# A change to a kernel

A Trainium2 kernel in raw Bass. Each change is traced through the code before it is run; then its result is given, and at the end why.

## The inputs

From the reference program:

~~~python
kernel_name = 'mk_conv_preact_d2_conv_nchw512_r4_bf2af3'
~~~

The reference program's inputs, by name, type and shape:

~~~text
x: float32 [8, 128, 16, 16]
L0_conv_sin: float32 [256, 16]
L0_conv_cos: float32 [256, 16]
L0_conv_w_qkvo: float32 [512, 128]
L0_conv_b_qkvo: float32 [512]
L0_conv_w_lepe: float32 [128, 1, 5, 5]
L0_conv_b_lepe: float32 [128]
L0_conv_w_proj: float32 [128, 128]
L0_conv_b_proj: float32 [128]
L1_conv_norm_w: float32 [128]
L1_conv_norm_b: float32 [128]
L1_conv_W_in: float32 [128, 32]
L1_conv_conv_w: float32 [64, 1, 4]
L1_conv_conv_b: float32 [64]
L1_conv_W_x: float32 [34, 64]
L1_conv_W_dt: float32 [64, 2]
L1_conv_b_dt: float32 [64]
L1_conv_A_log: float32 [64, 16]
L1_conv_D: float32 [64]
L1_conv_W_out: float32 [32, 64]
L1_conv_proj_w: float32 [128, 128]
L1_conv_proj_b: float32 [128]
L1_conv_skip_scale: float32 [1]
~~~

## The kernel

This version passes the check below. Parts that the changes do not touch are left out, as marked.

~~~python
from contextlib import ExitStack
import concourse.bass as bass
from concourse import mybir
F32 = mybir.dt.float32
BF16 = mybir.dt.bfloat16
ALU = mybir.AluOpType
ACT = mybir.ActivationFunctionType
AX_X = mybir.AxisListType.X
P = 128
B, C, H, W = 8, 128, 16, 16
T = H * W
HEADS, HD = 8, 16
Q, CM = 4, 32
DI, DS, DCONV, DTR = 64, 16, 4, 2
GROUPS, DD = 8, 8
KS, PAD = 5, 2
WP = W + 2 * PAD
PATCH = ((0, 0), (0, 1), (0, 3), (1, 3))
PLACES = ((0, 0), (0, 1), (1, -1), (1, 1), (2, 0), (3, -1), (3, 1), (4, 0))
# ... lines 20 to 26 stand in the diff
        out[name] = (at, width)
        at += width
    return out, at
W0, W0_COLS = columns([("wqkvo", 4 * C), ("bqkvo", 4), ("wlepe", Q * ROUNDS), ("blepe", 1), ("wproj", C),
                       ("bproj", 1), ("cos", T), ("sin", T)])
W1, W1_COLS = columns([("lnw", 1), ("lnb", 1), ("wxp", DI), ("wz", DI), ("convw", DI), ("convb", 1),
                       ("wBC", 2 * 2 * DS), ("wdt_in", P), ("wdt_out", P), ("bdt", 1), ("alog", GROUPS), ("D", 1),
                       ("wout", 2 * P), ("pw", C), ("pb", 1), ("skip", 1)])
CC, CC_COLS = columns([("group", P), ("eps", 1), ("ident", P), ("head", P), ("headq", P), ("rot", P), ("groupsum", P),
                       ("center", P), ("mean", P), ("half", P), ("zeps", 1), ("pick", 4 * P), ("place", P),
                       ("ident32", CM)])
def block_kernel(nc, x, w0, w1, cc, out):
    with ExitStack() as ctx:
        def sb(name, shape, dt=F32):
            return ctx.enter_context(nc.sbuf_tensor(name, shape, dt))
        sems = {}
        def S(name):
            if name not in sems:
                sems[name] = ctx.enter_context(nc.semaphore(name))
            return sems[name]
        X = sb("X", [P, B, T])
        W0s, W1s, CCs = sb("W0s", [P, W0_COLS]), sb("W1s", [P, W1_COLS]), sb("CCs", [P, CC_COLS])
        gst, gmv, gin = sb("gst", [P, B, 6]), sb("gmv", [P, B, 2]), sb("gin", [P, B, 2])
        gavg, gnv, gln, grs, gsq = (sb(n, [P, B, w]) for n, w in
                                    (("gavg", 2), ("gnv", 1), ("gln", 1), ("grs", 1), ("gsq", 1)))
        wpatch = sb("wpatch", [P, Q * ROUNDS, CM])
        wtap = sb("wtap", [P, DI])
        wdt = sb("wdt", [P, P])
        negA0, negA = sb("negA0", [P, GROUPS]), sb("negA", [P, GROUPS])
# ... lines 56 to 62 stand in the diff
            ("qsum", 1), ("Mq", P), ("nmx", 1), ("Ex", T), ("sumE", 1), ("rE", 1), ("ksum", 1), ("Mk", P)))
        vS, oS = sb("vS", [P, T]), [sb(f"oS_{j}", [P, T]) for j in range(2)]
        vpad = sb("vpad", [P, WP * WP + SHIFTS[-1]])
        V4 = sb("V4", [P, Q, WP * WP])
# ... lines 67 to 69 left out
        KVT, KVM = sb("KVT", [P, 4, P]), [sb(f"KVM_{j}", [P, P]) for j in range(2)]
# ... lines 71 to 73 left out
        xg, sq, lr, rr, xl = (sb(n, [P, T]) for n in ("xg", "sq", "lr", "rr", "xl"))
        XN = [sb(f"XN_{j}", [P, DCONV - 1 + T]) for j in range(2)]
        XN4 = sb("XN4", [P, Q, T])
        xk = [sb(f"xk_{j}", [P, T]) for j in range(2)]
# ... lines 78 to 97 stand in the diff
            for tile, table in ((W0s, W0), (W1s, W1), (CCs, CC)):
                if name in table:
                    a, w = table[name]
                    n = w if n is None else n
                    return tile[0:rows, a + i:a + i + n]
        def wait(eng, name, count):
            if not isinstance(count, int) or count > 0:
                eng.wait_ge(S(name), count)
        def begin(chain, b, j, at=0):
            steps = chain(b, j)
# ... lines 108 to 112 left out
        def periods(eng, chains, start, unit, finish):
            weights, front, mid, tail, back = chains
            def run(works, last):
                for s in range(last):
                    segment(works, s)
            def period(b, j, ahead=3, behind=True):
                works = []
                if behind:
                    works.append(begin(back, b - 1, 1 - j))
                if ahead > 0:
                    works.append(begin(tail, b + 1, 1 - j))
                if ahead > 1:
                    works.append(begin(mid, b + 2, j))
                if ahead > 2:
                    works.append(begin(front, b + 3, 1 - j))
                for g in range(GROUPS):
                    seg = iter(range(SIDES * g, SIDES * (g + 1)))
                    unit(b, j, g, lambda: segment(works, next(seg)), ahead > 0)
            f, m, t, w = PROLOGUE
            run([begin(tail, 0, 0, t[0]), begin(mid, 0, 0, m[0]), begin(mid, 1, 1, m[1]), begin(front, 0, 0, f[0]),
                 begin(front, 1, 1, f[1]), begin(front, 2, 0, f[2]), begin(weights, 0, 0, w[0])], 5 * SEGMENTS)
            start()
            period(0, 0, behind=False)
            with eng.Fori(0, (B - 4) // 2) as pair:
                period(2 * pair + 1, 1)
                period(2 * pair + 2, 0)
            for left in (2, 1, 0):
                period(B - 1 - left, (B - 1 - left) % 2, ahead=left)
            finish()
            run([begin(back, B - 1, 1)], SEGMENTS)
        SIDES = 4
        SEGMENTS = SIDES * GROUPS
        IDLE = 100 * SEGMENTS
        PROLOGUE = ((18, 48, 88), (48, 88), (90,), (29,))
        LAG = 1
# ... lines 148 to 153 stand in the diff
        block = ctx.enter_context(nc.Block())
        @block.sync
        def _(sp):
            sp.dma_start(X[:, 0:1, :], x_dram[:, 0:1, :]).then_inc(S("x0_loaded"), 16)
            cc_first = CC["ident"][0]
            sp.dma_start(CCs[:, 0:cc_first], cc[:, 0:cc_first]).then_inc(S("group_loaded"), 16)
            cc_split = CC["pick"][0]
            sp.dma_start(CCs[:, cc_first:cc_split], cc[:, cc_first:cc_split]).then_inc(S("cc_loaded"), 16)
            sp.dma_start(X[:, 1:, :], x_dram[:, 1:, :]).then_inc(S("x_loaded"), 16)
# ... lines 163 to 172 stand in the diff
                                 v_dram[:, off:off + WP * WP].rearrange("(q c) n -> c q n", q=Q)).then_inc(
                                     S("v_shifted"), 16)
            def mid(b, j):
                yield 24
                sp.wait_ge(S("xn_ready"), b + 1)
                sp.dma_start(xn_dram, XN[j][:]).then_inc(S("xn_out"), 16)
                yield 24
                sp.wait_ge(S("xn_out"), 16 * (b + 1))
                for k in range(DCONV):
# ... lines 182 to 213 stand in the diff
            mm = nc.tensor.matmul
            def setup():
                pe.wait_ge(S("group_loaded"), 16)
                averages(0, 0, 1, F0)
                pe.wait_ge(S("cc_loaded"), 16)
                pe.wait_ge(S("wqkvo_loaded"), 16)
            def averages(k, lo, hi, bank):
                pe.wait_ge(S("gin_ready"), k + 1)
                mm(bank[:, 0:2 * (hi - lo)], wt("group"), gin[:, lo:hi, :].rearrange("p b s -> p (b s)"),
# ... lines 223 to 237 stand in the diff
                yield 1
                pe.wait_ge(S("xg0_ready"), b + 1)
                wait(pe, "kvm_ready", b)
                for i in range(2):
                    last = mm(F0[:, T * i:T * i + T], wt("wqkvo", C * i, C), xg0[:], start=True, stop=True)
                last.then_inc(S("qk_done"), 1)
                yield 8
                pe.wait_ge(S("qk_act"), 2 * b + 2)
                for i in range(2):
                    last = mm(F0[:, T * i:T * i + T], wt("wqkvo", C * (2 + i), C), xg0[:], start=True, stop=True)
                last.then_inc(S("vo_done"), 1)
# ... lines 249 to 252 left out
                mm(F0[:, 0:T], Mq[:], kraw[:], start=True, stop=True).then_inc(S("eff_done"), 1)
                yield 19
                pe.wait_ge(S("kk_ready"), b + 1)
                mm(F0[:], wt("rot"), flat(QK[:]), start=True, stop=True).then_inc(S("rot_done"), 1)
# ... lines 257 to 259 left out
                mm(F0[:, 0:T], Mk[:], QK[:, 0, :], start=True, stop=True).then_inc(S("den_done"), 1)
# ... lines 261 to 263 left out
                for blk in range(2):
                    nc.tensor.transpose(F0[:, P * blk:P * blk + P], QKR[j][:, 1, P * blk:P * blk + P], wt("ident"))
                    last = nc.tensor.transpose(F0[:, 2 * P + P * blk:3 * P + P * blk], vS[:, P * blk:P * blk + P],
                                               wt("ident"))
                last.then_inc(S("kvT_done"), 1)
                yield 30
                pe.wait_ge(S("kvT_ready"), b + 1)
                for blk in range(2):
                    last = mm(F0[:, 0:P], KVT[:, blk, :], KVT[:, 2 + blk, :], start=(blk == 0), stop=(blk == 1))
                last.then_inc(S("kv_done"), 1)
            def mid(b, j):
                for n, (dy, dx) in enumerate(PLACES):
                    yield (0, 0, 4, 5, 6, 6, 7, 7)[n]
                    if n == 0:
                        pe.wait_ge(S("weights_ready"), 1)
                        pe.wait_ge(S("v_shifted"), 16 * len(SHIFTS) * (b + 1))
                        wait(pe, "xl_ready", b)
                    at = dy * WP + dx
                    for q in range(Q):
                        img = V4[:, q, at:at + H * WP].rearrange("p (h w) -> p h w", h=H)
                        last = mm(F1[CM * q:CM * q + CM, 0:T], wpatch[:, ROUNDS * q + n, :],
                                  img[:, :, 0:W],
                                  start=(n == 0), stop=(n == ROUNDS - 1))
                last.then_inc(S("lepe_done"), 1)
# ... lines 288 to 290 left out
                mm(F1[:, T:2 * T], KVM[j][:], QKR[j][:, 0, :], start=True, stop=True).then_inc(S("res_done"), 1)
                yield 12
                pe.wait_ge(S("u3_ready"), b + 1)
                mm(F1[:, 0:T], wt("wproj"), u3[:], start=True, stop=True).then_inc(S("proj_done"), 1)
                yield 15
                pe.wait_ge(S("gi_ready"), b + 1)
                mm(F1[:, T:T + 2], wt("groupsum"), gi[:], start=True, stop=True).then_inc(S("g2_done"), 1)
                yield 19
                pe.wait_ge(S("xg_ready"), b + 1)
                mm(F1[:, 0:T], wt("center"), xg[:], start=True, stop=True).then_inc(S("xc_done"), 1)
                yield 20
                pe.wait_ge(S("sq_ready"), b + 1)
                mm(F1[:, T:2 * T], wt("mean"), sq[:], start=True, stop=True).then_inc(S("var_done"), 1)
            def quarters(half):
                return XN4[:].rearrange("p (a h) t -> p a h t", h=2)[:, :, half, :]
            def tail(b, j):
# ... lines 307 to 312 stand in the diff
                yield 5
                pe.wait_ge(S("xs_ready"), b + 1)
                for kg in range(2):
                    for i in range(Q):
                        half, qq = divmod(i, 2)
                        last = mm(F2[CM * i:CM * i + CM, T * kg:T * kg + T], wt("wz", CM * kg, CM),
# ... lines 319 to 325 stand in the diff
                pe.wait_ge(S("abs_ready"), b + 1)
                mm(F2[0:2 * 2 * DS, :], wt("wBC"), flat(xs[j][:]), start=True, stop=True).then_inc(S("bc_done"), 1)
            def back(b, j):
# ... lines 329 to 352 stand in the diff
                pe.wait_ge(S("hc_ready"), GROUPS * b + g + 1)
                if g == 0:
                    wait(pe, "y2_ready", b)
                kg = g // 4
                if g % 4 == 0:
                    for i in range(Q):
                        half, qq = divmod(i, 2)
                        mm(Y[CM * i:CM * i + CM, T * kg:T * kg + T], dsel[:, 2 * half + kg, :], xs[j][:, qq, :],
                           start=True, stop=False)
                for i in range(Q):
                    last = mm(Y[CM * i:CM * i + CM, T * kg:T * kg + T], wt("place", CM * (g % 4), CM),
# ... lines 364 to 394 stand in the diff
            setup()
            periods(pe, (weights, front, mid, tail, back), start, unit, finish)
        @block.scalar
        def _(act):
            af = nc.scalar.activation
# ... lines 400 to 410 left out
            def deviations(k, lo, hi):
                act.wait_ge(S("gnv_ready"), k + 1)
                af(gln[:, lo:hi, :], gnv[:, lo:hi, :], ACT.Ln, bias=wt("eps"), scale=-1.0).then_inc(S("gln_ready"), 1)
                act.wait_ge(S("gln_ready"), k + 1)
                af(grs[:, lo:hi, :], gln[:, lo:hi, :], ACT.Exp, scale=-0.5).then_inc(S("grs_ready"), 1)
            def front(b, j):
                yield 2
                act.wait_ge(S("qk_done"), b + 1)
                for i in range(2):
                    bias, src = wt("bqkvo", i, 1), F0[:, T * i:T * i + T]
                    af(e_qk[:, i, :], src, ACT.Exp, bias=bias)
                    af(r_qk[:, i, :], src, ACT.Relu, bias=bias).then_inc(S("qk_act"), 1)
                yield 8
                act.wait_ge(S("q_ready"), b + 1)
                af(Mq[:], wt("headq"), ACT.Copy, scale=qsum[:]).then_inc(S("mq_ready"), 1)
                yield 10
                act.wait_ge(S("vo_done"), b + 1)
                wait(act, "lepe_done", b)
                af(vpad[:, 0:WP * WP].rearrange("p (h w) -> p h w", h=WP)[:, PAD:PAD + H, PAD:PAD + W],
                   F0[:, 0:T].rearrange("p (h w) -> p h w", h=H),
                   ACT.Identity, bias=wt("bqkvo", 2, 1)).then_inc(S("vpad_ready"), 1)
# ... lines 432 to 451 left out
                nc.scalar.copy(flat(KVT[:]), F0[:]).then_inc(S("kvT_ready"), 1)
            def mid(b, j):
                yield 13
                act.wait_ge(S("x1_ready"), b + 1)
                af(x1sq[:].unsqueeze(1), X[:, bass.ds(b, 1), :], ACT.Square, accum_out=gi[:, 1:2]).then_inc(
# ... lines 457 to 459 left out
                af(lnv[:], nv[:], ACT.Ln, bias=wt("eps"), scale=-1.0).then_inc(S("lnv_ready"), 1)
                yield 16
                act.wait_ge(S("lnv_ready"), b + 1)
                af(rs[:], lnv[:], ACT.Exp, scale=-0.5).then_inc(S("rs_ready"), 1)
                yield 18
                act.wait_ge(S("xc_done"), b + 1)
                af(sq[:], F1[:, 0:T], ACT.Square).then_inc(S("sq_ready"), 1)
                yield 20
                act.wait_ge(S("var_done"), b + 1)
                af(lr[:], F1[:, T:2 * T], ACT.Ln, bias=wt("eps")).then_inc(S("lr_ready"), 1)
                yield 20
                act.wait_ge(S("lr_ready"), b + 1)
                af(rr[:], lr[:], ACT.Exp, scale=-0.5).then_inc(S("rr_ready"), 1)
                yield 23
                act.wait_ge(S("xl_ready"), b + 1)
                wait(act, "z_done", b)
                wait(act, "xk_ready", b - 1)
                af(XN[j][:, DCONV - 1:], xl[:], ACT.Identity, bias=wt("lnb")).then_inc(S("xn_ready"), 1)
            def tail(b, j):
                yield 4
                act.wait_ge(S("xp_done"), b + 1)
                wait(act, "y_summed", GROUPS * (b - 1))
                af(flat(xs[j][:]), F2[:], ACT.Silu, bias=wt("convb")).then_inc(S("xs_ready"), 1)
                act.wait_ge(S("z_done"), b + 1)
                wait(act, "y2_ready", b - 1)
                af(flat(zs[j][:]), F2[:], ACT.Silu).then_inc(S("zs_ready"), 1)
                nc.scalar.preload_act_table_set("natural_log_exp_and_others")
                yield 4
                act.wait_ge(S("dt_done"), b + 1)
                wait(act, "delta_ready", b)
                af(rl[:], F2[:], ACT.Relu, bias=wt("bdt"))
                af(ab[:], F2[:], ACT.Abs, bias=wt("bdt")).then_inc(S("abs_ready"), 1)
                yield 4
                act.wait_ge(S("abs_ready"), b + 1)
                af(em[:], ab[:], ACT.Exp, scale=-1.0).then_inc(S("em_ready"), 1)
                yield 5
                act.wait_ge(S("em_ready"), b + 1)
                wait(act, "cor_ready", b)
                af(um1[:], em[:], ACT.Identity, bias=1.0).then_inc(S("um1_ready"), 1)
                yield 5
                af(lnu[:], em[:], ACT.Ln, bias=1.0).then_inc(S("lnu_ready"), 1)
                yield 6
                act.wait_ge(S("bc_done"), b + 1)
# ... lines 503 to 546 stand in the diff
                yield 23
                act.wait_ge(S("w0_loaded"), 16)
                act.wait_ge(S("w1_loaded"), 32)
                af(negA0[:], wt("alog"), ACT.Exp).then_inc(S("expA"), 1)
            setup()
            periods(act, (weights, front, mid, tail, back), start, unit, lambda: None)
        @block.gpsimd
        def _(pool):
            tt = nc.gpsimd.tensor_tensor
# ... lines 556 to 561 left out
            def front(b, j):
                yield 20
                pool.wait_ge(S("kk_ready"), b + 1)
                tt(t1[:], QK[:], wt("cos").unsqueeze(1).broadcast_to([P, 2, T]), ALU.mult).then_inc(S("t1_ready"), 1)
# ... lines 566 to 568 left out
                wait(pool, "res_done", b - 1)
                tt(QKR[j][:], t1[:], t2[:], ALU.add).then_inc(S("rope_ready"), 1)
            def mid(b, j):
                yield 10
                pool.wait_ge(S("u2_ready"), b + 1)
# ... lines 574 to 586 stand in the diff
                side()
                side()
                u = GROUPS * b + g
                pool.wait_ge(S("h_ready"), u + 1)
                if g == 0:
                    pool.wait_ge(S("bc_copied"), 16 * 2 * (b + 1))
                tt(hst[g % 4][:], hst[g % 4][:], flat(Cs[j][:]), ALU.mult).then_inc(S("hc_ready"), 1)
                side()
                side()
            def weights(b, j):
# ... lines 597 to 599 left out
        def _(dve):
# ... lines 601 to 605 left out
            def statistics(k, lo, hi, bank):
                for b in range(lo, hi):
                    dve.wait_ge(S(("x0_loaded", "x_loaded")[k]), 16)
                    v.bn_stats(gst[:, b, :], X[:, b, :]).then_inc(S("gst_ready"), 1)
                for b in range(lo, hi):
                    dve.wait_ge(S("gst_ready"), b + 1)
                    v.bn_aggr(gmv[:, b, :], gst[:, b, :]).then_inc(S("gmv_ready"), 1)
                dve.wait_ge(S("gmv_ready"), hi)
                means = gmv[:, lo:hi, 0:1]
                v.tensor_tensor(gsq[:, lo:hi, :], means, means, ALU.mult).then_inc(S("gsq_ready"), 1)
                v.tensor_copy(gin[:, lo:hi, 0:1], means)
                dve.wait_ge(S("gsq_ready"), 2 * k + 1)
                v.tensor_tensor(gin[:, lo:hi, 1:2], gsq[:, lo:hi, :], gmv[:, lo:hi, 1:2], ALU.add).then_inc(
                    S("gin_ready"), 1)
                dve.wait_ge(S("gavg_done"), k + 1)
                v.tensor_copy(gavg[:, lo:hi, :].rearrange("p b s -> p (b s)"), bank[:, 0:2 * (hi - lo)]).then_inc(
                    S("gavg_ready"), 1)
                dve.wait_ge(S("gavg_ready"), k + 1)
                averages = gavg[:, lo:hi, 0:1]
                v.tensor_tensor(gsq[:, lo:hi, :], averages, averages, ALU.mult).then_inc(S("gsq_ready"), 1)
                dve.wait_ge(S("gsq_ready"), 2 * k + 2)
                v.tensor_tensor(gnv[:, lo:hi, :], gsq[:, lo:hi, :], gavg[:, lo:hi, 1:2], ALU.subtract).then_inc(
# ... lines 628 to 634 stand in the diff
                v.tensor_tensor(wpatch[:], wt("ident32").unsqueeze(1).broadcast_to([P, Q * ROUNDS, CM]),
# ... lines 636 to 649 stand in the diff
            def front(b, j):
                yield 1
                dve.wait_ge(S("grs_ready"), 1 if isinstance(b, int) and b == 0 else 2)
                wait(dve, "vo_done", b)
                v.tensor_scalar(xg0[:].unsqueeze(1), X[:, bass.ds(b, 1), :], gavg[:, bass.ds(b, 1), 0:1],
                                grs[:, bass.ds(b, 1), :], ALU.subtract, ALU.mult).then_inc(S("xg0_ready"), 1)
                yield 5
                dve.wait_ge(S("qk_act"), 2 * b + 2)
                v.scalar_tensor_tensor(out=QK[:, 0, :], in0=e_qk[:, 0, :], scalar=1.0, in1=r_qk[:, 0, :],
                                       op0=ALU.min, op1=ALU.add, accum_out=qsum[:]).then_inc(S("q_ready"), 1)
                yield 5
                v.scalar_tensor_tensor(out=kraw[:], in0=e_qk[:, 1, :], scalar=1.0, in1=r_qk[:, 1, :],
                                       op0=ALU.min, op1=ALU.add).then_inc(S("k_ready"), 1)
                yield 14
                dve.wait_ge(S("eff_done"), b + 1)
                v.tensor_reduce(nmx[:], F0[:, 0:T], AX_X, ALU.max, negate=True).then_inc(S("nmx_ready"), 1)
# ... lines 666 to 671 left out
                v.scalar_tensor_tensor(out=QK[:, 1, :], in0=Ex[:], scalar=rE[:], in1=kraw[:],
                                       op0=ALU.mult, op1=ALU.mult, accum_out=ksum[:]).then_inc(S("kk_ready"), 1)
# ... lines 674 to 676 left out
                v.tensor_tensor(t2[:], F0[:].rearrange("p (a t) -> p a t", a=2),
                                wt("sin").unsqueeze(1).broadcast_to([P, 2, T]), ALU.mult).then_inc(S("t2_ready"), 1)
                yield 31
                dve.wait_ge(S("kv_done"), b + 1)
                wait(dve, "res_done", b - 1)
                v.tensor_tensor(KVM[j][:], F0[:, 0:P], wt("head"), ALU.mult).then_inc(S("kvm_ready"), 1)
            def mid(b, j):
# ... lines 684 to 686 left out
                v.tensor_tensor(u1[:], F1[:, T:2 * T], zS[j][:], ALU.mult).then_inc(S("u1_ready"), 1)
# ... lines 688 to 690 left out
                v.scalar_tensor_tensor(out=u2[:], in0=F1[:, 0:T], scalar=wt("blepe"), in1=u1[:],
                                       op0=ALU.add, op1=ALU.add).then_inc(S("u2_ready"), 1)
                yield 14
                dve.wait_ge(S("proj_done"), b + 1)
                xb = X[:, bass.ds(b, 1), :]
                v.scalar_tensor_tensor(out=xb, in0=F1[:, 0:T].unsqueeze(1), scalar=wt("bproj"), in1=xb,
                                       op0=ALU.add, op1=ALU.add, accum_out=gi[:, 0:1]).then_inc(S("x1_ready"), 1)
                yield 17
                dve.wait_ge(S("g2_done"), b + 1)
                v.tensor_copy(ga[:], F1[:, T:T + 2]).then_inc(S("ga_ready"), 1)
                yield 17
                dve.wait_ge(S("ga_ready"), b + 1)
                v.scalar_tensor_tensor(out=nv[:], in0=ga[:, 0:1], scalar=ga[:, 0:1], in1=ga[:, 1:2],
                                       op0=ALU.mult, op1=ALU.subtract).then_inc(S("nv_ready"), 1)
                yield 19
                dve.wait_ge(S("rs_ready"), b + 1)
                wait(dve, "xc_done", b)
                v.tensor_scalar(xg[:].unsqueeze(1), X[:, bass.ds(b, 1), :], ga[:, 0:1], rs[:], ALU.subtract,
                                ALU.mult).then_inc(S("xg_ready"), 1)
                yield 22
                dve.wait_ge(S("rr_ready"), b + 1)
# ... lines 712 to 768 stand in the diff
    from concourse.bass_utils import run_bass_kernel_spmd as run
    a = {k: np.asarray(v) for k, v in inputs.items()}
    f = np.float32
    def pack(table, cols, named):
        out = np.zeros((P, cols), f)
        for name, block in named.items():
            start, width = table[name]
            out[:block.shape[0], start:start + width] = block.reshape(block.shape[0], width)
        return out
    def col(v):
        return v.reshape(-1, 1)
    wlepe = np.zeros((len(PATCH), CM, Q, ROUNDS), f)
    placed = set()
    for n, (py, px) in enumerate(PLACES):
# ... lines 783 to 788 left out
    w0 = pack(W0, W0_COLS, {
# ... lines 790 to 792 left out
        "cos": np.tile(a["L0_conv_cos"].T, (HEADS, 1)), "sin": np.tile(a["L0_conv_sin"].T, (HEADS, 1))})
    W_in, W_x, W_out = a["L1_conv_W_in"], a["L1_conv_W_x"], a["L1_conv_W_out"]
    wout = np.zeros((P, 2, P), f)
    wz = np.zeros((DCONV, CM, DI), f)
    wz[DCONV - 1] = W_in[DI:].T
    for kg in range(2):
# ... lines 799 to 802 left out
    for half in range(2):
        wbc[half, :, half] = W_x[DTR:].T
    wbc = wbc.reshape(P, 2 * 2 * DS)
    both = lambda v: np.concatenate([v, v], 0)
    w1 = pack(W1, W1_COLS, {
        "lnw": col(a["L1_conv_norm_w"]), "lnb": col(a["L1_conv_norm_b"]), "wxp": np.tile(W_in[:DI].T, (DCONV, 1)),
        "wz": wz.reshape(P, DI),
        "convw": np.repeat(a["L1_conv_conv_w"][:, 0, :].T, CM, 0),
# ... lines 811 to 817 stand in the diff
    ident = np.eye(P, dtype=f)
    head = (c[:, None] // HD == c[None] // HD).astype(f)
# ... lines 820 to 830 stand in the diff
        "groupsum": (c[:, None] // 4 == c[None] // 4).astype(f) / (4 * T), "center": ident - f(1 / C),
# ... lines 832 to 838 stand in the diff
        arrays[name] = np.ascontiguousarray(v)
        args.append(nc.dram_tensor(name, v.shape, mybir.dt.from_np(v.dtype), kind="ExternalInput").ap())
    out = nc.dram_tensor("out", (B, C, H, W), F32, kind="ExternalOutput").ap()
    block_kernel(nc, *args, out)
    r = run(nc, [arrays], core_ids=[0])
    return r.results[0]["out"]
~~~

## The check

Each version is built for the chip and then run in the instruction-level simulator with its race detector on. The run must end, and the outputs must be finite and agree with the reference within bounds. A version can fail by a data race, a semaphore race, a deadlock, NaN or inf, wrong values, a read of memory that it has not written, or a refusal by the build. The simulator fills memory that was never written with NaN and refuses most reads of bytes that still belong to an earlier tile. The race detector takes semaphore waits and drains, with what follows from them, as order. Queue order serves between TensorE's matmuls and transposes, except in the row-tile case below; on another engine it does not order a compute instruction's write after an earlier compute instruction's read, whatever the distance. It also counts as data races, when nothing orders them, two engines on one PSUM bank and 32-partition quadrant, reads included; two matmuls from different row tiles of one tiling mode into one bank and quadrant; and two Pool instructions in which different Q7 cores both read or both write the same 16 partitions, the cores being counted from each operand's start partition. A wait on an engine's compute instruction covers its earlier compute instructions. Most reads of SBUF or PSUM bytes last written under another tensor's name are refused, padding included.

## Change 1, to the kernel above

~~~diff
--- before.py
+++ after.py
@@ -20,7 +20,7 @@
 ROUNDS = len(PLACES)
 SHIFTS = [y * WP + x for y, x in PATCH]
 GN_EPS = LN_EPS = 1e-5
-NPARTS = 3
+LOADS = 4
 def columns(widths):
     at, out = 0, {}
     for name, width in widths:
@@ -56,7 +56,6 @@
         bout = sb("bout", [P, 1])
         cwout = sb("cwout", [P, 2, P])
         dsel = sb("dsel", [P, 4, CM])
-        pick = sb("pick", [P, 4, P], BF16)
         xg0, e_qk, r_qk = sb("xg0", [P, T]), sb("e_qk", [P, 2, T]), sb("r_qk", [P, 2, T])
         QK, kraw = sb("QK", [P, 2, T]), sb("kraw", [P, T])
         qsum, Mq, nmx, Ex, sumE, rE, ksum, Mk = (sb(n, [P, w]) for n, w in (
@@ -78,20 +77,18 @@
         xs = [sb(f"xs_{j}", [P, 2, T]) for j in range(2)]
         zs = [sb(f"zs_{j}", [P, 2, T]) for j in range(2)]
         ab, rl, em, lnu, um1, cor, dl1 = (sb(n, [P, 2 * T]) for n in ("ab", "rl", "em", "lnu", "um1", "cor", "dl1"))
-        Z = sb("Z", [P, 2, 2 * T])
-        parts = [sb(f"part{i}", [P, 2, 2 * T], BF16) for i in range(NPARTS)]
-        R = [sb(f"R_{j}", [NPARTS * 32, 2, 2, 2, 2 * T], BF16) for j in range(2)]
+        delta = sb("delta", [P, 2 * T])
+        du = [sb(f"du_{j}", [P, 2 * T]) for j in range(2)]
+        dlt = [sb(f"dlt_{k}", [P, 4, T]) for k in range(LOADS)]
         bc = sb("bc", [2 * 2 * DS, 2 * T])
         Bs = [sb(f"Bs_{j}", [P, 2, 2 * T]) for j in range(2)]
         Cs = [sb(f"Cs_{j}", [P, 2, 2 * T]) for j in range(2)]
         dec = [sb(f"dec_{j}", [P, 4, T]) for j in range(4)]
-        bin_ = [sb(f"bin_{j}", [P, 4 * T]) for j in range(2)]
         hst = [sb(f"hst_{j}", [P, 4 * T]) for j in range(4)]
         y2 = sb("y2", [P, 2, T])
         sq2, lr2, rr2, xl2 = (sb(n, [P, T]) for n in ("sq2", "lr2", "rr2", "xl2"))
-        F0, F1, F2, F3, Y, D = (ctx.enter_context(nc.psum_tensor(n, [P, 512], F32))
-                                for n in ("F0", "F1", "F2", "F3", "Y", "D"))
-        DU = ctx.enter_context(nc.psum_tensor("DU", [P, 2, 512], F32))
+        F0, F1, F2, Y = (ctx.enter_context(nc.psum_tensor(n, [P, 512], F32)) for n in ("F0", "F1", "F2", "Y"))
+        DU = ctx.enter_context(nc.psum_tensor("DU", [P, 2, 2, 2 * T], F32))
         def flat(ap):
             return ap.rearrange("p a t -> p (a t)")
         def wt(name, i=0, n=None, rows=P):
@@ -148,6 +145,7 @@
         LEAD = 2
         v_dram = nc.dram_tensor("v_scratch", [P, WP * WP + SHIFTS[-1]], F32).ap()
         xn_dram = nc.dram_tensor("xn_scratch", [P, DCONV - 1 + T], F32).ap()
+        delta_dram = nc.dram_tensor("delta_scratch", [2, DI, 2, 2 * T], F32).ap()
         bc_dram = nc.dram_tensor("bc_scratch", [2, DS, 2 * 2 * T], F32).ap()
         x_dram = x.rearrange("b c h w -> c b (h w)")
         out_dram = out.rearrange("b c h w -> c b (h w)")
@@ -163,10 +161,10 @@
             sp.dma_start(CCs[:, cc_split:], cc[:, cc_split:]).then_inc(S("w1_loaded"), 16)
             sp.dma_start(W1s[:], w1).then_inc(S("w1_loaded"), 16)
             def front(b, j):
-                yield 4
+                yield 11
                 sp.wait_ge(S("vpad_ready"), b + 1)
                 sp.dma_start(v_dram, vpad[:]).then_inc(S("v_out"), 16)
-                yield 18
+                yield 20
                 sp.wait_ge(S("v_out"), 16 * (b + 1))
                 for n, off in enumerate(SHIFTS):
                     sp.dma_start(V4[CM * n:CM * n + CM, :, :],
@@ -182,32 +180,46 @@
                     sp.dma_start(XN4[CM * k:CM * k + CM, :, :],
                                  xn_dram[:, k:k + T].rearrange("(q c) t -> c q t", q=Q)).then_inc(S("xn_shifted"), 16)
             def tail(b, j):
-                yield 0
+                yield 7
                 sp.wait_ge(S("bc_ready"), b + 1)
                 sp.dma_start(bc_dram.rearrange("w s (h n) -> h (w s) n", h=2), bc[:]).then_inc(S("bc_out"), 16)
-                yield 4
+                yield 11
                 sp.wait_ge(S("bc_out"), 16 * (b + 1))
                 for which, copies in enumerate((Bs[j], Cs[j])):
-                    sp.dma_start(flat(copies[:]), bc_dram[which].unsqueeze(0).broadcast_to(
-                        [DD, DS, 2 * 2 * T])).then_inc(S("bc_copied"), 16)
-                for i in range(NPARTS):
-                    yield (16, 16, 16)[i]
-                    sp.wait_ge(S(f"part{i}_ready"), b + 1)
-                    for half in range(2):
-                        for kg in range(2):
-                            p0 = 64 * half + 32 * kg
-                            sp.dma_start(R[j][32 * i:32 * i + 32, kg, :, half, :],
-                                         parts[i][p0:p0 + 32, :, :]).then_inc(S("regrouped"), 16)
+                    sp.dma_start(flat(copies[:]), bc_dram[which].unsqueeze(1).broadcast_to(
+                        [DS, DD, 2 * 2 * T])).then_inc(S("bc_copied"), 16)
+                yield 14
+                sp.wait_ge(S("delta_ready"), b + 1)
+                wait(sp, "decay_ready", GROUPS * (b - 1))
+                for half in range(2):
+                    sp.dma_start(delta_dram[j, :, half, :], delta[DI * half:DI * half + DI, :]).then_inc(
+                        S("delta_out"), 16)
             def back(b, j):
                 yield 31
-                sp.wait_ge(S("f3_read"), b + 2)
+                sp.wait_ge(S("f2_read"), b + 2)
                 sp.dma_start(out_dram[:, bass.ds(b, 1), :], X[:, bass.ds(b, 1), :]).then_inc(S("stored"), 16)
+            def load_delta(b, j, g):
+                if g == 0:
+                    sp.wait_ge(S("delta_out"), 16 * 2 * (b + 1))
+                wait(sp, "decay_ready", GROUPS * b + g - LOADS + 1)
+                rows = delta_dram[j, DD * g:DD * g + DD].rearrange("d h n -> d (h n)")
+                sp.dma_start(flat(dlt[g % LOADS][:]), rows.unsqueeze(0).broadcast_to([DS, DD, 4 * T])).then_inc(
+                    S(f"delta_copied_{g % LOADS}"), 16)
+            def start():
+                for g in range(LOADS):
+                    load_delta(0, 0, g)
             def unit(b, j, g, side, more):
-                for _ in range(SIDES):
-                    side()
+                side()
+                side()
+                if g + LOADS < GROUPS:
+                    load_delta(b, j, g + LOADS)
+                elif more:
+                    load_delta(b + 1, 1 - j, g + LOADS - GROUPS)
+                side()
+                side()
             def weights(b, j):
                 yield from ()
-            periods(sp, (weights, front, mid, tail, back), lambda: None, unit, lambda: None)
+            periods(sp, (weights, front, mid, tail, back), start, unit, lambda: None)
             sp.wait_ge(S("stored"), 16 * B)
         @block.tensor
         def _(pe):
@@ -223,15 +235,15 @@
                    start=True, stop=True).then_inc(S("gavg_done"), 1)
             def weights(b, j):
                 yield 3
-                averages(1, 1, B, F3)
+                averages(1, 1, B, F2)
                 yield 9
                 pe.wait_ge(S("gavg_ready"), 2)
                 pe.wait_ge(S("w0_loaded"), 16)
                 pe.wait_ge(S("w1_loaded"), 32)
-                mm(F3[:, 0:P], wt("wdt_in", rows=DTR), wt("wdt_out", rows=DTR), start=True, stop=True)
-                mm(F3[:, P:P + 1], wt("pw"), wt("lnb"), start=True, stop=True)
+                mm(F2[:, 0:P], wt("wdt_in", rows=DTR), wt("wdt_out", rows=DTR), start=True, stop=True)
+                mm(F2[:, P:P + 1], wt("pw"), wt("lnb"), start=True, stop=True)
                 for kg in range(2):
-                    last = mm(F3[:, T + P * kg:T + P * kg + P], wt("wout", P * kg, P), wt("center"),
+                    last = mm(F2[:, T + P * kg:T + P * kg + P], wt("wout", P * kg, P), wt("center"),
                               start=True, stop=True)
                 last.then_inc(S("wprod_done"), 1)
             def front(b, j):
@@ -307,6 +319,7 @@
                 yield 4
                 pe.wait_ge(S("xn_shifted"), 16 * DCONV * (b + 1))
                 wait(pe, "bc_ready", b)
+                wait(pe, "f2_read", max(1, b - 1) if isinstance(b, int) else b - 1)
                 for half in range(2):
                     last = mm(F2[DI * half:DI * half + DI, :], wtap[:], quarters(half), start=True, stop=True)
                 last.then_inc(S("xp_done"), 1)
@@ -319,7 +332,6 @@
                                   XN4[:, 2 * qq + half, :], start=True, stop=True)
                 last.then_inc(S("z_done"), 1)
                 yield 6
-                pe.wait_ge(S("f3_read"), 1)
                 pe.wait_ge(S("zs_ready"), b + 1)
                 mm(F2[:], wdt[:], flat(xs[j][:]), start=True, stop=True).then_inc(S("dt_done"), 1)
                 yield 7
@@ -329,24 +341,23 @@
                 yield 16
                 pe.wait_ge(S("y2_ready"), b + 1)
                 pe.wait_ge(S("xk_ready"), b + 1)
-                pe.wait_ge(S("f3_read"), b + 1)
+                pe.wait_ge(S("f2_read"), b + 1)
+                pe.wait_ge(S("bc_ready"), min(b + 3, B) if isinstance(b, int) else b + 3)
                 for kg in range(2):
-                    mm(F3[:, 0:T], cwout[:, kg, :], y2[:, kg, :], start=(kg == 0), stop=False)
-                mm(F3[:, 0:T], wt("center"), xk[j][:], start=False, stop=True).then_inc(S("xc2_done"), 1)
+                    mm(F2[:, 0:T], cwout[:, kg, :], y2[:, kg, :], start=(kg == 0), stop=False)
+                mm(F2[:, 0:T], wt("center"), xk[j][:], start=False, stop=True).then_inc(S("xc2_done"), 1)
                 yield 24
                 pe.wait_ge(S("sq2_ready"), b + 1)
-                mm(F3[:, T:2 * T], wt("mean"), sq2[:], start=True, stop=True).then_inc(S("var2_done"), 1)
+                mm(F2[:, T:2 * T], wt("mean"), sq2[:], start=True, stop=True).then_inc(S("var2_done"), 1)
                 yield 28
                 pe.wait_ge(S("xl2_ready"), b + 1)
-                mm(F3[:, 0:T], wt("pw"), xl2[:], start=True, stop=True).then_inc(S("proj2_done"), 1)
-            def broadcast_delta(u, j, g, half):
-                wait(pe, "decay_ready", 2 * u + half)
-                mm(D[:], pick[0:NPARTS * 32, g % 4, :], R[j][:, g // 4, 0, half, :],
-                   start=True, stop=True).then_inc(S("delta_bc"), 1)
+                mm(F2[:, 0:T], wt("pw"), xl2[:], start=True, stop=True).then_inc(S("proj2_done"), 1)
             def broadcast_du(u, j, g):
-                wait(pe, "b_ready", u)
+                wait(pe, "h_ready", u - 1)
+                kg, s4 = divmod(g, 4)
                 for half in range(2):
-                    last = mm(DU[:, half, :], pick[0:NPARTS * 32, g % 4, :], R[j][:, g // 4, 1, half, :],
+                    p0 = DI * half + CM * kg
+                    last = mm(DU[:, g % 2, half, :], wt("pick", P * s4, P)[p0:p0 + CM], du[j][p0:p0 + CM, :],
                               start=True, stop=True)
                 last.then_inc(S("du_bc"), 1)
             def collect(b, j, g):
@@ -364,31 +375,23 @@
                               hst[g % 4][:, T * i:T * i + T], start=False, stop=(g % 4 == 3))
                 last.then_inc(S("y_summed"), 1)
             def start():
-                pe.wait_ge(S("regrouped"), 16 * 4 * NPARTS)
-                for g in range(LEAD):
-                    broadcast_delta(g, 0, g, 0)
-                    broadcast_du(g, 0, g)
-                    broadcast_delta(g, 0, g, 1)
+                pe.wait_ge(S("du_ready"), 1)
+                broadcast_du(0, 0, 0)
             def unit(b, j, g, side, more):
-                u, g2 = GROUPS * b + g + LEAD, (g + LEAD) % GROUPS
-                j2 = j if g + LEAD < GROUPS else 1 - j
-                ahead = g + LEAD < GROUPS or more
-                side()
-                if ahead:
-                    if g + LEAD == GROUPS:
-                        pe.wait_ge(S("regrouped"), 16 * 4 * NPARTS * (b + 2))
-                    broadcast_delta(u, j2, g2, 0)
-                side()
-                if ahead:
-                    broadcast_du(u, j2, g2)
+                u = GROUPS * b + g
+                side()
+                if g + 1 < GROUPS:
+                    broadcast_du(u + 1, j, g + 1)
+                elif more:
+                    pe.wait_ge(S("du_ready"), b + 2)
+                    broadcast_du(u + 1, 1 - j, 0)
+                side()
                 side()
                 if g >= LAG:
                     collect(b, j, g - LAG)
                 elif not isinstance(b, int) or b > 0:
                     collect(b - 1, 1 - j, GROUPS + g - LAG)
                 side()
-                if ahead:
-                    broadcast_delta(u, j2, g2, 1)
             def finish():
                 for g in range(GROUPS - LAG, GROUPS):
                     collect(B - 1, 1, g)
@@ -503,44 +506,37 @@
                 wait(act, "bc_copied", 16 * 2 * b)
                 wait(act, "hc_ready", GROUPS * (b - 1))
                 nc.scalar.copy(bc[:], F2[0:2 * 2 * DS, :]).then_inc(S("bc_ready"), 1)
-                yield 9
-                act.wait_ge(S("z_delta"), b + 1)
-                wait(act, "regrouped", 16 * 4 * NPARTS * b)
-                nc.scalar.copy(parts[0][:], Z[:]).then_inc(S("part0_ready"), 1)
-                yield 14
-                act.wait_ge(S("rem_ready"), b + 1)
-                nc.scalar.copy(parts[1][:], Z[:]).then_inc(S("part1_ready"), 1)
                 yield 16
                 wait(act, "xc2_done", b - 1)
                 af(xk[j][:], XN[j][:, DCONV - 1:], ACT.Copy, scale=wt("skip")).then_inc(S("xk_ready"), 1)
             def back(b, j):
                 yield 23
                 act.wait_ge(S("xc2_done"), b + 1)
-                af(sq2[:], F3[:, 0:T], ACT.Square).then_inc(S("sq2_ready"), 1)
+                af(sq2[:], F2[:, 0:T], ACT.Square).then_inc(S("sq2_ready"), 1)
                 yield 25
                 act.wait_ge(S("var2_done"), b + 1)
-                af(lr2[:], F3[:, T:2 * T], ACT.Ln, bias=wt("eps")).then_inc(S("lr2_ready"), 1)
+                af(lr2[:], F2[:, T:2 * T], ACT.Ln, bias=wt("eps")).then_inc(S("lr2_ready"), 1)
                 yield 25
                 act.wait_ge(S("lr2_ready"), b + 1)
                 af(rr2[:], lr2[:], ACT.Exp, scale=-0.5).then_inc(S("rr2_ready"), 1)
-            def decay(u, g, half):
-                if half == 0:
-                    wait(act, "h_ready", u - 3)
-                act.wait_ge(S("delta_bc"), 2 * u + half + 1)
-                af(dec[g % 4][:, 2 * half:2 * half + 2, 1:T], D[:].rearrange("p (q t) -> p q t", q=2)[:, :, 1:T],
-                   ACT.Exp, scale=negA[:, g:g + 1]).then_inc(S("decay_ready"), 1)
+            def decay(b, g):
+                wait(act, "h_ready", GROUPS * b + g - 3)
+                act.wait_ge(S(f"delta_copied_{g % LOADS}"), 16 * (GROUPS // LOADS * b + g // LOADS + 1))
+                af(dec[g % 4][:, :, 1:T], dlt[g % LOADS][:, :, 1:T], ACT.Exp, scale=negA[:, g:g + 1]).then_inc(
+                    S("decay_ready"), 1)
             def start():
                 act.wait_ge(S("negA_ready"), 1)
                 for g in range(LEAD):
-                    for half in range(2):
-                        decay(g, g, half)
+                    decay(0, g)
             def unit(b, j, g, side, more):
-                u, g2 = GROUPS * b + g + LEAD, (g + LEAD) % GROUPS
-                for half in range(2):
-                    side()
-                    side()
-                    if g + LEAD < GROUPS or more:
-                        decay(u, g2, half)
+                side()
+                side()
+                if g + LEAD < GROUPS:
+                    decay(b, g + LEAD)
+                elif more:
+                    decay(b + 1, g + LEAD - GROUPS)
+                side()
+                side()
             def weights(b, j):
                 yield 10
                 deviations(1, 1, B)
@@ -574,13 +570,20 @@
                 pool.wait_ge(S("o_ready"), b + 1)
                 tt(u3[:], u2[:], oS[j][:], ALU.mult).then_inc(S("u3_ready"), 1)
             def tail(b, j):
+                yield 8
+                pool.wait_ge(S("um1_ready"), b + 1)
+                nc.gpsimd.scalar_tensor_tensor(out=cor[:], in0=um1[:], scalar=1.0, in1=em[:],
+                                               op0=ALU.subtract, op1=ALU.subtract).then_inc(S("cor_ready"), 1)
+                pool.wait_ge(S("cor_ready"), b + 1)
+                pool.wait_ge(S("lnu_ready"), b + 1)
+                tt(dl1[:], lnu[:], cor[:], ALU.subtract).then_inc(S("dl1_ready"), 1)
                 yield 12
-                pool.wait_ge(S("part0_ready"), b + 1)
-                tt(Z[:], Z[:], parts[0][:], ALU.subtract).then_inc(S("rem_ready"), 1)
-                yield 16
-                pool.wait_ge(S("rem_ready"), b + 1)
-                pool.wait_ge(S("part1_ready"), b + 1)
-                tt(parts[2][:], Z[:], parts[1][:], ALU.subtract).then_inc(S("part2_ready"), 1)
+                pool.wait_ge(S("dl1_ready"), b + 1)
+                wait(pool, "delta_out", 16 * 2 * b)
+                tt(delta[:], dl1[:], rl[:], ALU.add).then_inc(S("delta_ready"), 1)
+                pool.wait_ge(S("delta_ready"), b + 1)
+                wait(pool, "du_bc", GROUPS * (b - 1))
+                tt(du[j][:], delta[:], flat(xs[j][:]), ALU.mult).then_inc(S("du_ready"), 1)
             def back(b, j):
                 yield from ()
             def unit(b, j, g, side, more):
@@ -628,7 +631,7 @@
                     S("gnv_ready"), 1)
             def weights(b, j):
                 yield 0
-                statistics(1, 1, B, F3)
+                statistics(1, 1, B, F2)
                 yield 8
                 dve.wait_ge(S("w0_loaded"), 16)
                 dve.wait_ge(S("w1_loaded"), 32)
@@ -636,14 +639,13 @@
                                 wt("wlepe").unsqueeze(2).broadcast_to([P, Q * ROUNDS, CM]), ALU.mult)
                 yield 11
                 v.tensor_tensor(wtap[:], wt("wxp"), wt("convw"), ALU.mult)
-                v.tensor_scalar(dsel[:].rearrange("p a m -> p (a m)"), wt("ident"), wt("D"), None, ALU.mult)
-                yield 17
-                v.tensor_copy(pick[:].rearrange("p a m -> p (a m)"), wt("pick")).then_inc(S("weights_ready"), 1)
+                v.tensor_scalar(dsel[:].rearrange("p a m -> p (a m)"), wt("ident"), wt("D"), None, ALU.mult).then_inc(
+                    S("weights_ready"), 1)
                 yield 24
                 dve.wait_ge(S("wprod_done"), 1)
-                v.tensor_tensor(wdt[:], F3[:, 0:P], wt("half"), ALU.mult)
-                v.tensor_copy(flat(cwout[:]), F3[:, T:2 * T])
-                v.tensor_tensor(bout[:], F3[:, P:P + 1], wt("pb"), ALU.add).then_inc(S("f3_read"), 1)
+                v.tensor_tensor(wdt[:], F2[:, 0:P], wt("half"), ALU.mult)
+                v.tensor_copy(flat(cwout[:]), F2[:, T:2 * T])
+                v.tensor_tensor(bout[:], F2[:, P:P + 1], wt("pb"), ALU.add).then_inc(S("f2_read"), 1)
                 yield 24
                 dve.wait_ge(S("expA"), 1)
                 v.tensor_scalar(negA[:], negA0[:], -1.0, None, ALU.mult).then_inc(S("negA_ready"), 1)
@@ -712,57 +714,38 @@
                 v.scalar_tensor_tensor(out=xl[:], in0=F1[:, 0:T], scalar=wt("lnw"), in1=rr[:],
                                        op0=ALU.mult, op1=ALU.mult).then_inc(S("xl_ready"), 1)
             def tail(b, j):
-                yield 10
-                dve.wait_ge(S("um1_ready"), b + 1)
-                v.scalar_tensor_tensor(out=cor[:], in0=um1[:], scalar=1.0, in1=em[:],
-                                       op0=ALU.subtract, op1=ALU.subtract).then_inc(S("cor_ready"), 1)
-                yield 10
-                dve.wait_ge(S("cor_ready"), b + 1)
-                dve.wait_ge(S("lnu_ready"), b + 1)
-                v.tensor_tensor(dl1[:], lnu[:], cor[:], ALU.subtract).then_inc(S("dl1_ready"), 1)
-                yield 10
-                dve.wait_ge(S("dl1_ready"), b + 1)
-                wait(dve, "part2_ready", b)
-                v.tensor_tensor(Z[:, 0, :], dl1[:], rl[:], ALU.add).then_inc(S("delta_ready"), 1)
-                yield 11
-                dve.wait_ge(S("delta_ready"), b + 1)
-                v.tensor_tensor(Z[:, 1, :], Z[:, 0, :], flat(xs[j][:]), ALU.mult).then_inc(S("z_delta"), 1)
+                yield from ()
             def back(b, j):
                 yield 4
                 dve.wait_ge(S("y_summed"), GROUPS * (b + 1))
                 v.tensor_tensor(flat(y2[:]), Y[:], flat(zs[j][:]), ALU.mult).then_inc(S("y2_ready"), 1)
                 yield 27
                 dve.wait_ge(S("rr2_ready"), b + 1)
-                v.scalar_tensor_tensor(out=xl2[:], in0=F3[:, 0:T], scalar=wt("lnw"), in1=rr2[:],
+                v.scalar_tensor_tensor(out=xl2[:], in0=F2[:, 0:T], scalar=wt("lnw"), in1=rr2[:],
                                        op0=ALU.mult, op1=ALU.mult).then_inc(S("xl2_ready"), 1)
                 yield 31
                 dve.wait_ge(S("proj2_done"), b + 1)
                 xb = X[:, bass.ds(b, 1), :]
-                v.scalar_tensor_tensor(out=xb, in0=F3[:, 0:T].unsqueeze(1), scalar=bout[:], in1=xb,
-                                       op0=ALU.add, op1=ALU.add).then_inc(S("f3_read"), 1)
-            def times_b(b, u, j, g):
+                v.scalar_tensor_tensor(out=xb, in0=F2[:, 0:T].unsqueeze(1), scalar=bout[:], in1=xb,
+                                       op0=ALU.add, op1=ALU.add).then_inc(S("f2_read"), 1)
+            def unit(b, j, g, side, more):
+                u = GROUPS * b + g
+                steps = flat(DU[:, g % 2])
                 dve.wait_ge(S("du_bc"), u + 1)
                 if g == 0:
                     dve.wait_ge(S("bc_copied"), 16 * 2 * (b + 1))
-                wait(dve, "h_ready", u - 1)
-                v.tensor_tensor(bin_[g % 2][:], flat(DU[:]), flat(Bs[j][:]), ALU.mult).then_inc(S("b_ready"), 1)
-            def unit(b, j, g, side, more):
-                u = GROUPS * b + g
-                if g + 1 < GROUPS:
-                    times_b(b, u + 1, j, g + 1)
-                elif more:
-                    times_b(b + 1, u + 1, 1 - j, 0)
+                v.tensor_tensor(steps, steps, flat(Bs[j][:]), ALU.mult).then_inc(S("b_ready"), 1)
                 side()
                 side()
                 dve.wait_ge(S("b_ready"), u + 1)
-                dve.wait_ge(S("decay_ready"), 2 * u + 2)
+                dve.wait_ge(S("decay_ready"), u + 1)
                 wait(dve, "y_summed", u - 3)
-                v.tensor_tensor_scan(hst[g % 4][:], flat(dec[g % 4][:]), bin_[g % 2][:], 0.0,
+                v.tensor_tensor_scan(hst[g % 4][:], flat(dec[g % 4][:]), steps, 0.0,
                                      ALU.mult, ALU.add).then_inc(S("h_ready"), 1)
                 side()
                 side()
             setup()
-            periods(dve, (weights, front, mid, tail, back), lambda: times_b(0, 0, 0, 0), unit, lambda: None)
+            periods(dve, (weights, front, mid, tail, back), lambda: None, unit, lambda: None)
 def kernel(**inputs):
     import numpy as np
     import concourse.bacc as bacc
@@ -811,7 +794,7 @@
         "convb": col(both(a["L1_conv_conv_b"])),
         "wBC": wbc,
         "wdt_in": both(W_x[:DTR].T).T, "wdt_out": both(a["L1_conv_W_dt"]).T, "bdt": col(both(a["L1_conv_b_dt"])),
-        "alog": a["L1_conv_A_log"].reshape(GROUPS, DD * DS).T, "D": col(both(a["L1_conv_D"])), "wout": wout,
+        "alog": a["L1_conv_A_log"].reshape(GROUPS, DD, DS).transpose(2, 1, 0).reshape(P, GROUPS), "D": col(both(a["L1_conv_D"])), "wout": wout,
         "pw": a["L1_conv_proj_w"].T, "pb": col(a["L1_conv_proj_b"]),
         "skip": np.broadcast_to(a["L1_conv_skip_scale"].reshape(1, 1), (P, 1))})
     c = np.arange(P)
@@ -820,11 +803,11 @@
     rot = np.zeros((P, P), f)
     rot[c[1::2], c[0::2]] = -1
     rot[c[0::2], c[1::2]] = 1
-    pick = np.zeros((NPARTS, 32, 4, P), f)
+    pick = np.zeros((Q, CM, 4, P), f)
     place = np.zeros((P, 4, CM), f)
     for s in range(4):
-        place[c, s, DD * s + c // DS] = 1
-        pick[:, DD * s + c // DS, s, c] = 1
+        place[c, s, DD * s + c % DD] = 1
+        pick[:, DD * s + c % DD, s, c] = 1
     cc = pack(CC, CC_COLS, {
         "ident": ident, "head": head, "headq": head * f(HD ** -0.5 / T), "rot": rot,
         "group": (c[:, None] // 4 == c[None] // 4).astype(f) / 4,
@@ -832,7 +815,7 @@
         "mean": np.full((P, P), 1 / C, f), "zeps": np.full((P, 1), 1e-6, f),
         "half": (c[:, None] // DI == c[None] // DI).astype(f), "eps": np.full((P, 1), LN_EPS, f),
         "ident32": ident[:, :CM] + ident[:, CM:2 * CM] + ident[:, 2 * CM:3 * CM] + ident[:, 3 * CM:],
-        "pick": pick.reshape(NPARTS * 32, 4 * P), "place": place})
+        "pick": pick.reshape(P, 4 * P), "place": place})
     nc = bacc.Bacc("TRN2", target_bir_lowering=False, num_devices=1)
     arrays, args = {}, []
     for name, v in (("x", a["x"]), ("w0", w0), ("w1", w1), ("cc", cc)):
~~~

### Trace

1. Hunks in order.
   - `NPARTS` becomes `LOADS = 4`.
   - SBUF: `pick` (bf16), `Z`, `parts`, `R`, `bin_` go; `delta`, `du[2]`, `dlt[4]` come.
   - PSUM: `F3` and `D` go; `DU` becomes [P,2,2,512].
   - DRAM: `delta_scratch` is added.
   - SP: new segment numbers, delta store, `load_delta`, transposed B/C broadcast.
   - PE: F3 work moves to F2, with `f2_read` and `bc_ready` waits; `broadcast_du` uses fp32 `wt("pick")` and `du`.
   - ACT: the two part copies go; `decay` reads `dlt`.
   - Pool: computes cor, dl1, delta, du.
   - DVE: tail empty; B multiply in place in `DU`; scan reads `DU`.
   - Host: `alog`, `pick`, `place` use partition s*8+d.

2. Space. PSUM: F0, F1, F2, Y are four banks; DU has 2*2*512 fp32, four banks; eight in all, exactly full. SBUF removed per partition: 1024+4096+6144+16384+8192 = 35840 bytes. Added: 2048+4096+16384 = 22528. It shrinks.

3. Layout. The B/C broadcast `[DS, DD, ...]` puts state s, channel d at partition 8s+d. `dlt` uses `rows.unsqueeze(0).broadcast_to([DS, DD, 4 * T])`, the same. `alog` transposed (2,1,0) gives rows (s,d), columns g. `pick` and `place` use `c % DD`. For g=5, half=1: kg=1, s4=1, p0=96; the row picked is 96+8+d, channel 40+d = 8*5+d. Columns of 4T run (half, qq), matching `T * i` in `collect`. All agree.

4. Operand legality of `broadcast_du`. Stationary and moving both start at p0 in {0,32,64,96}, K=32, N=512, one bank. Are two row tiles ever in one bank together? In one call the halves use different banks. Bank (0,half) gets row tile 64*half at g=2 and 64*half+32 at g=4. `wait(pe, "h_ready", u - 1)` requires scan u-2, which followed `du_bc` of u-2. Ordered. The `pick` columns arrive with `w1_loaded`, on which PE waits for 32 in `weights`; the pack now has all 128 rows.

5. DU reuse. `tensor_tensor(steps, steps, flat(Bs...))` has one PSUM input, the scan one, both within the VectorE rule; output is fp32, which the Trainium skill's PSUM page allows. The scan waits `b_ready` u+1, so the same-engine read-after-write is fenced. PE rewrites the slot only after scan u-2. While DVE uses slot g%2, PE writes the other pair of banks. No collision.

6. dec, dlt. Decay u waits `h_ready` u-3, so scan u-4 has read `dec[g % 4]`. The scan waits `decay_ready` u+1, matching one increment per unit now. Each dlt slot gets two loads per image; decay (b=0,g=4) waits 16*(0+1+1)=32 on `delta_copied_0`, correct; (b=3,g=7) waits 16*(6+1+1)=128, the eighth load. A slot's next load waits `decay_ready` u-3, the decay of u-4, which had waited that semaphore: one DMA in flight per semaphore. Column 0 of `dec` is not written by decay; its initialisation is in left-out, unchanged lines.

7. delta_dram and `delta_out`. Tail b writes `delta_dram[j]` after `decay_ready` 8(b-1), so image b-2's loads have landed. Loads of image b wait 32(b+1). Could image b+1's increments help meet that wait? SP issues them at a later tail, segment 14 of the next period, while the wait stands in the unit g=4 before it, or in `start`. Pool's wait of 32b precedes delta b's production, so image b cannot help it either. Closed.

8. Pool chain. cor waits `um1_ready`; dl1 waits `cor_ready` and `lnu_ready`; delta waits `dl1_ready`; du waits `delta_ready`. Write-after-read: cor b+1 follows Pool's wait on `dl1_ready` b+1; dl1 b+1 follows the wait on `delta_ready` b+1. Delta b overwrites what du b-1 read: `dl1_ready` b+1 belongs to a later Pool instruction than du b-1 and covers it. du[j] waits `du_bc` 8(b-1), image b-2's broadcasts. ACT rewrites rl only after `delta_ready` b; em and lnu follow it; um1 waits `cor_ready` b. All operands start at partition 0 in SBUF, so each Q7 core keeps its partitions. Whether the builder takes `scalar_tensor_tensor` on GpSimd is not settled by the Trainium skill; it is a plain SBUF elementwise form.

9. F2 shared by tail and back. Could back overwrite tail data? Back b runs in period b+1 from segment 16, tail b+2 at segments 4 to 7. Back waits `bc_ready` b+3, ACT's last F2 read of tail b+2. At back 6: min(9,8)=8, reachable. Tail b waits `f2_read` b-1: value 1 from weights plus backs 0 to b-3, exactly the backs issued in earlier periods. Tail 2 waits 1, tail 3 waits 2 (back 0). In the loop tail 2*pair+2 waits at least 1. Inside back: var2 follows `sq2_ready`, proj2 follows `xl2_ready`, each after the F2 readers. `wdt`, `cwout`, `bout` precede `f2_read` 1, which tail 0 requires, so the dropped `f3_read` wait is replaced. `wtap` and `dsel` sit before `weights_ready`, awaited by PE in mid 0.

10. Deadlock, period b with tail b+1. PE at segment 4 waits `f2_read` b: back b-2, DVE's segment 31 in period b-1, whose unit 7 needs `du_bc` issued by PE in unit 6. Fine. ACT is held at segment 4 for `dt_done`, which PE issues at segment 6 before `collect(b,0)`; ACT has already issued decays 0 to 2. `bc_done` comes at PE segment 7 after `collect(b,0)`, needing scan 0, Pool unit 0 and `y2_ready` b. DVE's y2 at segment 4 needs `collect(b-1,7)`, placed in PE unit 0. SP at segment 7 waits `bc_ready`; loads up to g=5 are out. SP at segment 14 follows load g=7 and waits Pool segment 12, which needs scans through unit 2; ACT's decays for them are out. PE unit 7 waits `du_ready` b+2, Pool segment 12. No cycle.

11. Start. The prologue runs 160 segments; tail 0 begins at 90, ACT reaches bc at 96, SP at 97 and 101, Pool delta at 102, SP store at 104, all before `start()`. SP then loads four slots, waiting 32; PE broadcasts unit 0 after `du_ready` 1; ACT decays two units. The front moves (11, 20) follow vpad at ACT segment 10: front 2 at 88 needs `lepe_done` 2 from PE segment 95, before ACT's 98. Mid b+2 comes a period after its shifts. Closed.

12. B/C slots. Bs[j] is rewritten only after ACT's `hc_ready` 8(b-1) and `bc_copied` 32b, which cover image b-2's multiply and close the shared count. xs[j] is rewritten after `y_summed` 8(b-1), which follows Pool's du read through `du_bc`.

13. Weighing. No printed line gives a race, cycle or layout mismatch. The riskiest new access is back's write into F2, shared with the tail, closed by `pe.wait_ge(S("bc_ready"), min(b + 3, B) ...)` and the tail's `f2_read` wait. The residue is the GpSimd instruction's acceptance and the unseen lines. The forecast is a pass.

Verdict before the run: it passes the check (chance of passing: 80 in 100).

### Result

The version was refused by the build.

~~~text
ValueError: I-2197: Engine Pool is invalid for TensorScalarPtr instruction. Must be DVE. A scalar_tensor_tensor runs only on the Vector engine (DVE), and the compiler refuses the program. Use nc.vector.scalar_tensor_tensor
  line 129, in periods: run([begin(tail, 0, 0, t[0]), begin(mid, 0, 0, m[0]), begin(mid, 1, 1, m[1]), begin(front, 0, 0, f[0]),
  line 114, in run: segment(works, s)
  line 109, in segment: work[1] = work[2] + next(work[0], IDLE)
  line 575, in tail: nc.gpsimd.scalar_tensor_tensor(out=cor[:], in0=um1[:], scalar=1.0, in1=em[:],
~~~

## Trying a fix

The message names Engine Pool, the TensorScalarPtr instruction and line 575 in the Pool tail: `nc.gpsimd.scalar_tensor_tensor(out=cor[:], ...)`. That form runs only on DVE, so the build stops while `periods` traces `begin(tail, 0, 0, t[0])`. Step 8 left the acceptance of this form open. The change set it off by moving `cor` from the DVE tail to the Pool tail. The other moved steps, `dl1`, `delta` and `du`, are plain `tt` calls, and no other printed Pool line uses the refused form. A repair can compute `cor` on DVE and keep the rest on Pool. The write of `cor` for image b then crosses engines against Pool's read in `dl1` of image b-1, so DVE must wait for `dl1_ready` b. Splitting the sum on Pool would need more scratch, so DVE is the smaller place.

~~~diff
--- before.py
+++ after.py
@@ -572,7 +572,4 @@
             def tail(b, j):
                 yield 8
-                pool.wait_ge(S("um1_ready"), b + 1)
-                nc.gpsimd.scalar_tensor_tensor(out=cor[:], in0=um1[:], scalar=1.0, in1=em[:],
-                                               op0=ALU.subtract, op1=ALU.subtract).then_inc(S("cor_ready"), 1)
                 pool.wait_ge(S("cor_ready"), b + 1)
                 pool.wait_ge(S("lnu_ready"), b + 1)
@@ -715,5 +712,9 @@
                                        op0=ALU.mult, op1=ALU.mult).then_inc(S("xl_ready"), 1)
             def tail(b, j):
-                yield from ()
+                yield 8
+                dve.wait_ge(S("um1_ready"), b + 1)
+                wait(dve, "dl1_ready", b)
+                v.scalar_tensor_tensor(out=cor[:], in0=um1[:], scalar=1.0, in1=em[:],
+                                       op0=ALU.subtract, op1=ALU.subtract).then_inc(S("cor_ready"), 1)
             def back(b, j):
                 yield 4
~~~

The refused form now stands on DVE, as before the change. Pool still waits for `cor_ready` b+1, and ACT's wait for `delta_ready` b covers the read of `em` through Pool. DVE at segment 8 waits for ACT's segment 5, which needs PE's segment 6 but no DVE step from segment 8 on, so no cycle appears. No space is added. The remaining risk is a second fault that the early refusal hid, in F2 sharing, `DU` or unseen lines. Chance of passing: 77 in 100.

The patched version passed the check.

The run confirms that the build takes `cor` on DVE and that the waits hold in the check; the patched version was not run on a chip. The patch cures the fault and gives up one part of the change, `cor` on Pool. The try's "so DVE must wait for `dl1_ready` b" is false. ACT waits for `delta_ready` b before it rewrites `rl`, and Pool's `delta` of image b-1 had waited for that image's `dl1`. DVE's wait for `um1_ready` b+1, a later ACT instruction, therefore already covers Pool's read of `cor`. The added `wait(dve, "dl1_ready", b)` only states that order directly; no run left it out. The first try's "more scratch" is false: `cor[:]` could itself hold the intermediate of a split sum.

## Why change 1 failed

An engine takes only the instruction forms that are legal for it, and reachable operands do not make a form legal. The rule for this form comes from the build's message. Before the change `cor` was issued through `nc.vector`, and the printed Pool compute lines used `tt` alone. The refusal comes while the program is traced, so no semaphore, schedule or data value is involved.

On a chip. The build refuses this version, so no program exists and nothing reaches a chip.

The trace in hindsight. Step 8 met the fault and left it. It said that acceptance of `scalar_tensor_tensor` on GpSimd was not settled and called it "a plain SBUF elementwise form"; step 13 carried it only as a residue beside a pass at 80. Being elementwise in SBUF does not make a form legal, since an instruction can be bound to one engine.

The printed code gave a warning. Every other printed `scalar_tensor_tensor` is issued through `v`, and the removed `cor` line was on DVE, while the other printed Pool compute lines use `tt`. That does not prove the limit, but it made this the one printed form new to its engine, and so a likelier first failure than the F2 waits that step 13 ranked riskiest.

The orderings that step 8 gives for `rl`, `em` and `lnu` hold, and the patched version passed with ACT's waits unchanged.

To carry over. When a change moves an instruction to another engine, check that this engine takes that instruction form at all, not only that its operands lie in memory the engine can reach; `scalar_tensor_tensor` is accepted only on the Vector engine.
